# A change to a kernel

A Trainium2 kernel in raw Bass. Each change is traced through the code before it is run; then its result is given, and at the end why.

## The inputs

The reference program's inputs, by name, type and shape:

~~~text
L0_attn_hidden_states: float32 [8, 512, 128]
L0_attn_Wq: float32 [128, 128]
L0_attn_bq: float32 [128]
L0_attn_Wk: float32 [128, 128]
L0_attn_bk: float32 [128]
L0_attn_Wv: float32 [128, 128]
L0_attn_bv: float32 [128]
L0_attn_Wo: float32 [128, 128]
L0_attn_bo: float32 [128]
L0_attn_lambda_q1: float32 [16]
L0_attn_lambda_k1: float32 [16]
L0_attn_lambda_q2: float32 [16]
L0_attn_lambda_k2: float32 [16]
L0_attn_ln_w: float32 [128]
L0_attn_ln_b: float32 [128]
L0_ffn_W1: float32 [8, 128, 512]
L0_ffn_b1: float32 [8, 512]
L0_ffn_W2: float32 [8, 512, 128]
L0_ffn_b2: float32 [8, 128]
~~~

## The kernel

This version passes the check below. Parts that the changes do not touch are left out, as marked.

~~~python
import concourse.bass as bass
from concourse import mybir
from contextlib import ExitStack
F32 = mybir.dt.float32
BF16 = mybir.dt.bfloat16
I32 = mybir.dt.int32
ALU = mybir.AluOpType
ACT = mybir.ActivationFunctionType
AX = mybir.AxisListType
P = 128
B, S, D = 8, 512, 128
HEADS, HD = 8, 16
HALF = HEADS // 2
C = S // P
NT = B * C
EXP = 8
FF = 4 * D
FC = FF // P
FT = NT + (EXP * (P - 1)) // P
LAM_INIT = 0.8
OUT_SCALE = 1.0 - LAM_INIT
EPS = 1e-5
SCALE = 1.0 / HD ** 0.5
PARTS = 3
Q_PART = [0, 1, 2, 0, 1, 0]
K_PART = [0, 0, 0, 1, 1, 2]
MAX_ROW = len(Q_PART) * HD
KROWS = MAX_ROW + PARTS
VW = 32
STK = 3
PR = 8
# ... lines 32 to 62 stand in the diff
        at(qkv + 7 if b else -25.9, "project", b, 1)
        at(qkv + 5 if b else -25.6, "split", b, 0)
        at(qkv + 9 if b else -25.5, "split", b, 1)
        at(32 * b + LAG - 27.8 if b else FOLD_AT + 0.2, "values", b)
# ... lines 67 to 73 left out
        for grp in (2 * b, 2 * b + 1):
# ... lines 75 to 77 left out
            at(16 * grp + LAG + 22.2, "turn_o", grp)
        at(32 * b + LAG + 39.5, "norm_o", b)
        slack = Z_SLACK if b < B - 1 else 0
        at(32 * b + LAG + 43.8 + slack, "scale_o", b)
# ... lines 82 to 95 stand in the diff
        at(t - TT, "turn_tile", f)
        at(t, "hidden", f, 0)
        at(t + H1, "hidden", f, 1)
        at(t + D0, "down_first", f)
# ... lines 100 to 105 left out
    last = 32 * B + LAG
    at(last + 4.5, "gate")
    for b in range(B):
        at(last + FINISH_AT[b], "finish", b)
    return [s for _, _, s in sorted(steps)]
def gated_attention_moe(nc, x, wq, bq, wk, bk, wv, bv, wo, bo, lq1, lk1, lq2, lk2,
                        ln_w, ln_b, w1, b1, w2, b2, out):
# ... lines 113 to 128 stand in the diff
        def sb(name, shape, dt=F32):
            return ctx.enter_context(nc.sbuf_tensor(name, shape, dt))
        def bank(name):
            return ctx.enter_context(nc.psum_tensor(name, [P, 512], F32))
        def sem(name):
            return ctx.enter_context(nc.semaphore(name))
# ... lines 135 to 141 stand in the diff
        wk_sb = sb("wk_sb", [P, D])
        wv_sb = sb("wv_sb", [P, D])
        wo_sb = sb("wo_sb", [P, D])
        wqk = sb("wqk", [P, 2, D])
        qk_bias = sb("qk_bias", [P, 2])
# ... lines 147 to 158 left out
        wo_eff = sb("wo_eff", [P, D])
        bo_eff = sb("bo_eff", [P, D])
        table = sb("table", [P, (EXP + 1) * TW])
        w2_sb = sb("w2_sb", [P, (EXP + 1) * FF])
# ... lines 163 to 172 stand in the diff
        qs = sb("qs", [P, STK, HEADS, S], BF16)
        ks = sb("ks", [P, STK, HEADS, S], BF16)
        va = sb("va", [P, 2, C, HALF, VW])
        neg_max = sb("neg_max", [P, 2, HEADS * C])
# ... lines 177 to 179 left out
        ident_bf = sb("ident_bf", [P, P], BF16)
        ones_bf = sb("ones_bf", [PARTS, S], BF16)
        b1_rows = sb("b1_rows", [EXP * FC, P])
# ... lines 183 to 194 left out
        xin = s_sb
        v01 = sb("v01", [P, NT])
# ... lines 197 to 203 left out
        tile_end = sb("tile_end", [P, EXP])
        tile_base = sb("tile_base", [P, EXP])
        base = sb("base", [P, EXP])
        slot_f = sb("slot_f", [P, NT])
# ... lines 208 to 214 stand in the diff
        hT = sb("hT", [P, 2, 2 * FC, P])
        work = hT[:, :, :, :].rearrange("p a k n -> p (a k n)")
        cmp = work[:, 0:512]
# ... lines 218 to 223 stand in the diff
        pv_bank = bank("pv_bank")
        ring = [bank(f"ring{i}") for i in range(RING)]
        consts_ready = sem("consts_ready")
        iota_ready = sem("iota_ready")
# ... lines 228 to 233 stand in the diff
        folded = sem("folded")
        lnb_ready = sem("lnb_ready")
        qk_loaded = sem("qk_loaded")
        qk_folded = sem("qk_folded")
        bias_ready = sem("bias_ready")
        table_ready = sem("table_ready")
        x_loaded = [sem(f"x_loaded{b}") for b in range(B)]
# ... lines 241 to 247 stand in the diff
        high_ready = sem("high_ready")
        rest_ready = sem("rest_ready")
        mid_ready = sem("mid_ready")
        low_ready = sem("low_ready")
        stacked = [sem(f"stacked{i}") for i in range(STK)]
# ... lines 253 to 260 left out
        ones_stacked = sem("ones_stacked")
# ... lines 262 to 264 left out
        o_copied = sem("o_copied")
        attn_ready = sem("attn_ready")
        stats_o_ready = sem("stats_o_ready")
        rstd_o_ready = sem("rstd_o_ready")
# ... lines 269 to 281 stand in the diff
        y_ready = sem("y_ready")
        y_stored = [sem(f"y_stored{i}") for i in range(2)]
        gathered = [sem(f"gathered{b}") for b in range(B)]
        gate_ready = sem("gate_ready")
# ... lines 286 to 295 left out
        def finish(eng, ops, b, link):
            eng.wait_ge(gate_ready, b * GATE_STEPS // B + 1)
            eng.wait_ge(x_reloaded[b], 16)
            eng.wait_ge(s_ready, b + 1)
            tok = slice(C * b, C * b + C)
            link(ops.tensor_tensor(s_sb[:, tok, :], s_sb[:, tok, :], yg[:, tok, :], ALU.mult))
            return ops.tensor_tensor(s_sb[:, tok, :], s_sb[:, tok, :], x_again[:, tok, :], ALU.add)
        @block.sync
# ... lines 304 to 344 stand in the diff
                    sp.wait_ge(max_turned, grp + 1)
                    sp.dma_start(qs[MAX_ROW:KROWS, b % STK, g2 * HALF:(g2 + 1) * HALF, :],
                                 max_rows[:, g2, :]).then_inc(max_stacked, 16)
# ... lines 348 to 360 stand in the diff
                    sp.dma_start(pair[:, f % WB, :], table[:, bass.ds(e * TW, 2 * TW)]).then_inc(pair_loaded[f % WB], 16)
                elif kind == "store_tile":
                    f = s[1]
                    sp.wait_ge(y_ready, f + 1)
                    sp.dma_start(sorted_y[f * P:(f + 1) * P, :], y_sb[:, f % 2, :]).then_inc(y_stored[f % 2], 16)
                elif kind == "reload_x":
                    for i in range(WB):
                        sp.wait_ge(pair_loaded[i], 16 * len(range(i, FT, WB)))
                    for b in range(B):
                        sp.dma_start(x_again[:, C * b:C * b + C, :], x_v[b]).then_inc(x_reloaded[b], 16)
                elif kind == "finish":
                    b = s[1]
                    if b in POOL_FINISH:
                        sp.wait_ge(pool_out_ready, POOL_FINISH.index(b) + 1)
                    else:
                        sp.wait_ge(out_ready, DVE_FINISH.index(b) + 1)
                    sp.dma_start(out_v[b], s_sb[:, C * b:C * b + C, :]).then_inc(out_stored, 16)
            sp.wait_ge(out_stored, 16 * B)
        @block.gpsimd
        def _(pool):
            chain = [0]
            def link(ins):
                chain[0] += 1
                ins.then_inc(pool_chain, 1)
                pool.wait_ge(pool_chain, chain[0])
            g = nc.gpsimd
            link(g.memset(ident[:, :], 0.0))
            link(g.affine_select(out=ident[:, :], in_=ident[:, :], compare_op=ALU.not_equal, fill=1.0,
                                 base=0, pattern=[[-1, P]], channel_multiplier=1))
            link(g.memset(ones[:, :], 1.0))
# ... lines 391 to 412 stand in the diff
                    pool.wait_ge(rest_ready, n + 1)
                    if b >= 1:
                        pool.wait_ge(stacked[(b - 1) % STK], 12 * 16 * ((b - 1) // STK + 1))
                    g.tensor_copy(parts[:, i, 1, :], rest[:, i, :]).then_inc(mid_ready, 1)
                    pool.wait_ge(mid_ready, n + 1)
                    g.tensor_tensor(parts[:, i, 2, :], rest[:, i, :], parts[:, i, 1, :],
                                    ALU.subtract).then_inc(low_ready, 1)
                elif kind == "norm_o":
                    b = s[1]
                    pool.wait_ge(stats_o_ready, b + 1)
                    if b >= 1:
                        pool.wait_ge(z_ready, b)
                    link(g.tensor_scalar(var_eps_o[:, :], mv_o[:, :, 1], EPS, None, ALU.add))
# ... lines 426 to 446 stand in the diff
                            bass.IndirectOffsetOnAxis(ap=slot[:, t:t + 1], axis=0)).then_inc(gathered[t // C], 16)
# ... lines 448 to 480 stand in the diff
                elif kind == "project":
                    b, i = s[1:]
                    act.wait_ge(shared_filled, fills[s])
                    if b == 0:
                        act.wait_ge(qk_loaded, 16 * 4)
                    if b >= 1:
                        act.wait_ge(stacked[(b - 1) % STK], 12 * 16 * ((b - 1) // STK + 1))
                    a.activation(parts[:, i, 0, :], shared[:, :], ACT.Identity,
                                 bias=qk_bias[:, i:i + 1]).then_inc(high_ready, 1)
                elif kind == "split" and s[1] < 2:
                    b, i = s[1:]
                    act.wait_ge(rest_ready, 2 * b + i + 1)
                    a.activation(parts[:, i, 1, :], rest[:, i, :], ACT.Copy).then_inc(mid_ready, 1)
                elif kind == "exp":
# ... lines 495 to 498 left out
                    a.activation(probs[:, n % PR, :], exp_bank[n % 2][:, :], ACT.Exp,
                                 scale=SCALE).then_inc(exp_done, 1)
                elif kind == "copy_o":
                    grp = s[1]
                    act.wait_ge(pv_done, 4 * grp + 4)
                    if grp >= 2:
                        act.wait_ge(shared_filled, fills[("turn_o", grp - 2)])
                    a.activation(oT[:, grp % 2, :], pv_bank[:, :], ACT.Copy).then_inc(o_copied, 1)
                elif kind == "turn_z":
                    act.wait_ge(shared_filled, fills[s])
# ... lines 509 to 511 left out
                elif kind == "hidden" and s[2] == 0:
# ... lines 513 to 516 left out
                    for c in range(FC):
                        last = a.activation(hT[:, f % 2, c, :], shared[:, c * P:(c + 1) * P], ACT.Relu,
                                            bias=pair[:, f % WB, T_B1 + c:T_B1 + c + 1])
                    last.then_inc(hid_ready[0], 1)
                elif kind == "gate":
                    for b in range(B):
                        act.wait_ge(gathered[b], 16 * C)
                    for q in range(GATE_STEPS):
                        part = yg[:, NT // GATE_STEPS * q:NT // GATE_STEPS * (q + 1), :]
                        a.activation(part, part, ACT.Silu, scale=0.5).then_inc(gate_ready, 1)
        @block.vector
        def _(dve):
            v = nc.vector
            chain = [0]
            def link(ins):
                chain[0] += 1
                ins.then_inc(dve_chain, 1)
                dve.wait_ge(dve_chain, chain[0])
# ... lines 535 to 537 left out
            v.memset(va[:, :, :, :, HD:HD + 1], 1.0).then_inc(dve_consts, 1)
            def fold():
                dve.wait_ge(lam_dots, 64)
                link(v.tensor_tensor(lam_prod[:, :, :], lams[:, 0:2, :], lams[:, 2:4, :], ALU.mult))
                v.tensor_reduce(lam_dot[:, :], lam_prod[:, :, :], AX.X, ALU.add).then_inc(lam_dots, 1)
# ... lines 543 to 545 left out
                dve.wait_ge(small_loaded, 16 * SMALL)
                w = HALF * HD
                v.scalar_tensor_tensor(wv_eff[:, :], wv_sb[:, w:2 * w], neg_lam[:, 0:1], wv_sb[:, 0:w],
                                       ALU.mult, ALU.add)
# ... lines 550 to 568 stand in the diff
                                     iota[:, 1:16].unsqueeze(1).to_broadcast([P, NT, 15]), ALU.is_ge))
                link(v.tensor_reduce(n_abs[:, :], c3, AX.X, ALU.add))
                link(v.tensor_scalar(sign[:, :], v01[:, :], 0.0, 2.0, ALU.is_ge, ALU.mult))
                link(v.scalar_tensor_tensor(h[:, :], sign[:, :], -1.0, n_abs[:, :], ALU.add, ALU.mult))
# ... lines 573 to 579 left out
                v.tensor_reduce(count[:, :], onehot[:, :, :], AX.X, ALU.add).then_inc(count_ready, 1)
# ... lines 581 to 584 left out
            def make_slots(fill, shared):
                dve.wait_ge(shared_filled, fill)
# ... lines 587 to 593 left out
                v.scalar_tensor_tensor(base[:, :], tile_base[:, :], float(P), shared[:, 0:EXP],
                                       ALU.mult, ALU.add).then_inc(counts_read, 1)
                dve.wait_ge(counts_read, 1)
                dve.wait_ge(seen_ready, 1)
                link(v.tensor_tensor(base[:, :], base[:, :], seen[:, :, 0], ALU.subtract))
                link(v.tensor_tensor(seen[:, :, :], seen[:, :, :],
                                     base[:, :].unsqueeze(2).to_broadcast([P, EXP, NT]), ALU.add))
# ... lines 601 to 606 stand in the diff
                                     tile_base[:, 1:EXP].unsqueeze(1).to_broadcast([P, FT, EXP - 1]), ALU.is_ge))
                link(v.tensor_reduce(texp_f[:, :], c1, AX.X, ALU.add))
                v.tensor_copy(texp[:, :], texp_f[:, :]).then_inc(texp_ready, 1)
            for s in steps:
                kind = s[0]
                shared = ring[uses[s] % RING] if s in uses else None
                if kind == "stats":
                    b = s[1]
# ... lines 615 to 628 stand in the diff
                    if b >= 2:
                        dve.wait_ge(shared_filled, fills[("values", b - 2)])
                    v.tensor_copy(xT[:, b % 2, :], shared[:, :]).then_inc(xT_ready, 1)
                elif kind == "project":
                    b, i = s[1:]
                    dve.wait_ge(high_ready, 2 * b + i + 1)
                    if b >= 1:
                        dve.wait_ge(low_ready, 2 * b + i - 1)
                    v.scalar_tensor_tensor(rest[:, i, :], shared[:, :], qk_bias[:, i:i + 1], parts[:, i, 0, :],
                                           ALU.add, ALU.subtract).then_inc(rest_ready, 1)
                elif kind == "split" and s[1] < 2:
                    b, i = s[1:]
                    dve.wait_ge(mid_ready, 2 * b + i + 1)
                    v.tensor_tensor(parts[:, i, 2, :], rest[:, i, :], parts[:, i, 1, :],
                                    ALU.subtract).then_inc(low_ready, 1)
                elif kind == "values":
                    b = s[1]
                    dve.wait_ge(shared_filled, fills[s])
# ... lines 647 to 649 left out
                    v.tensor_tensor(va[:, b % 2, :, :, 0:HD],
                                    shared[:, 0:C * w].rearrange("p (c i d) -> p c i d", c=C, d=HD),
                                    bv_eff[:, :].rearrange("p (i d) -> p i d", d=HD).unsqueeze(1)
                                    .to_broadcast([P, C, HALF, HD]), ALU.add).then_inc(va_ready, 1)
# ... lines 654 to 679 left out
                elif kind == "b1":
                    dve.wait_ge(shared_filled, fills[s])
                    tab = table[:, :].rearrange("p (e w) -> p e w", e=EXP + 1)
                    rows = shared[:, 0:EXP * FC].rearrange("p (e c) -> p e c", c=FC)
                    v.tensor_copy(tab[:, 0:EXP, T_B1:T_B1 + FC], rows)
                    v.tensor_copy(tab[:, EXP, T_B1:T_B1 + FC], rows[:, 0, :]).then_inc(b1_ready, 1)
                elif kind == "turn_o":
# ... lines 687 to 695 left out
                    v.tensor_tensor(attn[:, b % 2, :, g2 * HALF * HD:(g2 + 1) * HALF * HD]
                                    .rearrange("p c (i d) -> p c i d", d=HD), o4[:, :, :, 0:HD],
                                    inv_sum[:, :].rearrange("p (c i) -> p c i", c=C).unsqueeze(3)
                                    .to_broadcast([P, C, HALF, HD]), ALU.mult).then_inc(attn_ready, 1)
                elif kind == "norm_o":
# ... lines 701 to 704 left out
                    for c in range(C):
                        last = v.bn_stats(stats_o[:, c, :], attn[:, b % 2, c, :])
                    link(last)
                    for c in range(C):
                        last = v.bn_aggr(mv_o[:, c, :], stats_o[:, c, :])
                    last.then_inc(stats_o_ready, 1)
                elif kind == "scale_o":
                    b = s[1]
                    dve.wait_ge(rstd_o_ready, b + 1)
                    if b >= 1:
                        dve.wait_ge(shared_filled, fills[("turn_z", b - 1)])
                    for c in range(C):
                        last = v.tensor_scalar(z[:, c, :], attn[:, b % 2, c, :], rstd_o[:, c:c + 1],
                                               shift_o[:, c:c + 1], ALU.mult, ALU.add)
                    last.then_inc(z_ready, 1)
# ... lines 720 to 731 stand in the diff
                                             w[:, :].rearrange("p (h d) -> p h d", d=HD))
                    last.then_inc(qk_folded, 1)
                elif kind == "fold":
                    fold()
# ... lines 736 to 743 stand in the diff
                    elif s[1] == 1:
                        make_slots(fills[s], shared)
                    else:
                        tile_experts()
                elif kind == "turn_tile":
                    f = s[1]
                    dve.wait_ge(shared_filled, fills[s])
                    if f >= 2:
                        dve.wait_ge(shared_filled, fills[("hidden", f - 2, 1)])
                    v.tensor_copy(xsT[:, f % 2, :], shared[:, 0:P]).then_inc(xsT_ready, 1)
                elif kind == "hidden" and s[2] == 1:
                    f = s[1]
                    dve.wait_ge(shared_filled, fills[s])
                    if f >= 2:
                        dve.wait_ge(shared_filled, fills[("down", f - 2)])
                    for c in range(FC):
                        last = v.tensor_scalar(hT[:, f % 2, FC + c, :], shared[:, c * P:(c + 1) * P],
                                               pair[:, f % WB, TW + T_B1 + c:TW + T_B1 + c + 1], 0.0,
                                               ALU.add, ALU.max)
                    last.then_inc(hid_ready[1], 1)
                elif kind == "down":
                    f = s[1]
                    dve.wait_ge(shared_filled, fills[s])
                    if f >= 2:
                        dve.wait_ge(y_stored[f % 2], 16 * (f // 2))
                    v.tensor_tensor(y_sb[:, f % 2, :], shared[:, 0:D], pair[:, f % WB, T_B2:T_B2 + D],
                                    ALU.add).then_inc(y_ready, 1)
# ... lines 771 to 773 left out
        def _(pe):
            t = nc.tensor
            def free(use):
                if use >= RING:
                    pe.wait_ge(*reader[use - RING])
            reader = {}
            for s, use in uses.items():
                kind = s[0]
                reader[use] = {
# ... lines 783 to 786 left out
                    "b1": lambda: (b1_ready, 1),
                    "turn_o": lambda: (attn_ready, s[1] + 1),
                    "turn_z": lambda: (zT_ready, s[1] + 1),
# ... lines 790 to 795 stand in the diff
                    "hidden": lambda: (hid_ready[s[2]], s[1] + 1),
                }[kind]()
            pe.wait_ge(consts_ready, 1)
            for s in steps:
                kind = s[0]
# ... lines 801 to 807 stand in the diff
                    last.then_inc(shared_filled, 1)
                elif kind == "bias_o":
                    pe.wait_ge(folded, 1)
                    free(uses[s])
                    t.matmul(shared[:, 0:D], lnb_wide[:, :], wo_sb[:, :], start=True, stop=True).then_inc(shared_filled, 1)
                elif kind == "project":
# ... lines 814 to 819 left out
                    t.matmul(shared[:, :], wqk[:, i, :], xT[:, b % 2, :], start=True, stop=True).then_inc(shared_filled, 1)
                elif kind == "values":
# ... lines 822 to 826 left out
                    for c in range(C):
                        last = t.matmul(shared[:, c * w:(c + 1) * w], xT[:, b % 2, c * P:(c + 1) * P], wv_eff[:, :],
                                        start=True, stop=True)
                    last.then_inc(shared_filled, 1)
                elif kind == "score":
# ... lines 832 to 834 left out
                    if col == 0:
                        pe.wait_ge(stacked[b % STK], 12 * 16 * (b // STK + 1))
# ... lines 837 to 865 left out
                elif kind == "pv":
# ... lines 867 to 874 left out
                    for i in range(HALF):
                        last = t.matmul(pv_bank[VW * i:VW * (i + 1), :], va[:, b % 2, kc, i, :],
                                        probs[:, (4 * n4 + i) % PR, :], start=(kc == 0), stop=(kc == C - 1))
                    last.then_inc(pv_done, 1)
                elif kind == "turn_o":
# ... lines 880 to 882 left out
                    for c in range(C):
                        last = t.transpose(shared[:, c * P:(c + 1) * P], oT[:, grp % 2, c * P:(c + 1) * P], ident[:, :])
                    last.then_inc(shared_filled, 1)
                elif kind == "turn_z":
                    pe.wait_ge(z_ready, s[1] + 1)
                    free(uses[s])
                    for c in range(C):
                        last = t.transpose(shared[:, c * P:(c + 1) * P], z[:, c, :], ident[:, :])
                    last.then_inc(shared_filled, 1)
                elif kind == "project_o":
                    pe.wait_ge(zT_ready, s[1] + 1)
                    free(uses[s])
                    for c in range(C):
                        last = t.matmul(shared[:, c * D:(c + 1) * D], zT[:, c * P:(c + 1) * P], wo_eff[:, :],
                                        start=True, stop=True)
                    last.then_inc(shared_filled, 1)
                elif kind == "route" and s[1] == 1:
                    pe.wait_ge(count_ready, 1)
# ... lines 901 to 911 stand in the diff
                        pe.wait_ge(pair_loaded[f % WB], 16 * (f // WB + 1))
                        pe.wait_ge(xsT_ready, f + 1)
                    free(uses[s])
                    for c in range(FC):
                        o = j * TW + T_W1 + c * P
                        last = t.matmul(shared[:, c * P:(c + 1) * P], pair[:, f % WB, o:o + P], xsT[:, f % 2, :],
                                        start=True, stop=True)
                    last.then_inc(shared_filled, 1)
                elif kind in ("down_first", "down"):
                    f = s[1]
                    half = int(kind == "down")
# ... lines 923 to 925 left out
                    pe.wait_ge(hid_ready[half], f + 1)
                    if half == 0:
                        free(uses[s])
                    for k in ks_of:
                        last = t.matmul(shared[:, 0:D], hT[:, f % 2, k, :], w2_sb[:, bass.ds(w2_at[k - FC * half], D)],
                                        start=(k == 0), stop=(k == 2 * FC - 1))
                    if half == 1:
                        last.then_inc(shared_filled, 1)
# ... lines 934 to 954 left out
~~~

## The check

Each version is built for the chip and then run in the instruction-level simulator with its race detector on. The run must end, and the outputs must be finite and agree with the reference within bounds. A version can fail by a data race, a semaphore race, a deadlock, NaN or inf, wrong values, a read of memory that it has not written, or a refusal by the build. The simulator fills memory that was never written with NaN and refuses most reads of bytes that still belong to an earlier tile.

## Change 1, to the kernel above

~~~diff
--- before.py
+++ after.py
@@ -32,31 +32,40 @@
 T_B2, T_W1, T_B1 = 0, D, D + FF
 TW = D + FF + FC
 LAG = 24
-FFN_FIRST = 48.6
-FFN_PACE = 4.0
+FFN_FIRST = 26.0
+FFN_PACE = 5.0
 H1, D0, D1 = 1.01, 3.0, 4.0
 TT = 1.3
-STATS_AT = (-31, -30.9, -27.5, -26.5, -26.4, -26.3, -25.4, -25.3)
-NORM_AT = (-30, -29.8, -25.2, -25.19, -25.18, -25.17, -25.16, -25.15)
+STATS_AT = (-31, -30.9, -30.5, -28.5, -27.5, -25.1, -25.0, -24.9)
+SHIFT_AT = (-30.7, -30.3, -28.6, -27.4, -25.05, -24.95, -24.85, -24.8)
+NORM_AT = (-30, -29.8, -28.4, -26.2, -24.9, -24.7, -24.75, -24.6)
+POOL_NORM = (6, 7)
 QKV_AT = (-27, 4, 40, 72, 104, 136, 168, 200)
 GATHER_PACE = 3.9
 EXP_OFF, PV_OFF = 0.2, 3.5
 Z_SLACK = 4
-FOLD_AT = 12
+FOLD_AT = 20
 GATE_STEPS = 4
 POOL_FINISH = (5, 6)
 DVE_FINISH = tuple(b for b in range(B) if b not in POOL_FINISH)
 FINISH_AT = (8.1, 8.2, 12.1, 12.2, 14.5, 8.1, 8.2, 18)
-ROUTE_AT = (5.5, 10.5, 16.5)
+ROUTE_AT = (-22, -21, -20)
+ROWS_AT = (-19, -18.9, -18.8, -18.7)
+INVERT_AT = -18
+EXPERTS_AT = tuple(-22.5 + 0.05 * e for e in range(EXP))
+ROW_GROUPS = 4
 RING = 3
 WB = 3
+XS = 3
 def schedule():
     steps = []
     def at(time, *step):
         steps.append((time, len(steps), step))
     for b in range(B):
         at(STATS_AT[b], "stats", b)
+        at(SHIFT_AT[b], "shift", b)
         at(NORM_AT[b], "norm", b)
+        at(NORM_AT[b] + 0.01, "store_xn", b)
         qkv = QKV_AT[b]
         at(qkv, "transpose_x", b)
         at(qkv + 3 if b else -26, "project", b, 0)
@@ -82,14 +91,19 @@
         at(32 * b + LAG + 46.3 + slack, "turn_z", b)
         at(32 * b + LAG + 49.3 + slack, "project_o", b)
     at(-29.7, "fold_qk")
-    at(0.5, "load_experts")
+    for e in range(EXP):
+        at(EXPERTS_AT[e], "load_expert", e)
+    at(EXPERTS_AT[-1] + 0.01, "ones")
     at(FOLD_AT, "fold")
     at(FOLD_AT + 0.1, "bias_o")
-    at(30.3, "b1")
-    at(31.3, "table")
+    at(FOLD_AT + 0.5, "b1")
+    at(FOLD_AT + 0.6, "table")
     for i in range(3):
         at(ROUTE_AT[i], "route", i)
-    at(ROUTE_AT[1], "scatter")
+    at(ROWS_AT[0] - 0.1, "tokens")
+    for q in range(ROW_GROUPS):
+        at(ROWS_AT[q], "rows", q)
+    at(INVERT_AT, "invert")
     t = FFN_FIRST
     for f in range(FT):
         at(t - 6, "load_tile", f)
@@ -113,16 +127,16 @@
     steps = schedule()
     uses, fills = {}, {}
     for s in steps:
-        if s == ("route", 1) or s[0] in ("transpose_x", "project", "values", "turn_max", "turn_o", "turn_z",
+        if s == ("route", 1) or s[0] in ("invert", "transpose_x", "project", "values", "turn_max", "turn_o", "turn_z",
                                          "project_o", "bias_o", "b1", "turn_tile", "down_first", "hidden"):
             uses[s] = len(set(uses.values()))
         elif s[0] == "down":
             uses[s] = uses[("down_first", s[1])]
         if s in uses and s[0] != "down_first":
             fills[s] = len(fills) + 1
-    x_v = x.rearrange("b (c p) d -> b p c d", p=P)
-    out_v = out.rearrange("b (c p) d -> b p c d", p=P)
-    sorted_x = nc.dram_tensor("sorted_x", (FT * P, D), F32, kind="Internal").ap()
+    x_v = x.rearrange("b (p c) d -> b p c d", c=C)
+    out_v = out.rearrange("b (p c) d -> b p c d", c=C)
+    xn_rows = nc.dram_tensor("xn_rows", (NT * P, D), F32, kind="Internal").ap()
     sorted_y = nc.dram_tensor("sorted_y", (FT * P, D), F32, kind="Internal").ap()
     ctx = ExitStack()
     with ctx:
@@ -135,7 +149,8 @@
         ident = sb("ident", [P, P])
         before = sb("before", [P, P])
         ones = sb("ones", [P, P])
-        iota_i = sb("iota_i", [P, 40], I32)
+        iota_bf = sb("iota_bf", [P, P], BF16)
+        row_of = sb("row_of", [P, 1])
         iota = sb("iota", [P, 40])
         neg_half = sb("neg_half", [P, C])
         wq_sb = sb("wq_sb", [P, D])
@@ -163,10 +178,10 @@
         xn = sb("xn", [P, NT, D])
         yg = xn
         stats = sb("stats", [P, C, 6])
-        mv = sb("mv", [P, 2, C, 2])
-        var_eps = sb("var_eps", [P, C])
-        rstd = sb("rstd", [P, 2, C])
-        shift = sb("shift", [P, 2, C])
+        mv = sb("mv", [P, NT, 2])
+        var_eps = sb("var_eps", [P, NT])
+        rstd = sb("rstd", [P, NT])
+        shift = sb("shift", [P, NT])
         xT = sb("xT", [P, 2, S])
         parts = sb("parts", [P, 2, PARTS, S], BF16)
         rest = sb("rest", [P, 2, S])
@@ -208,7 +223,8 @@
         slot = sb("slot", [P, NT], I32)
         texp_f = sb("texp_f", [P, FT])
         texp = sb("texp", [P, FT], I32)
-        xs = sb("xs", [P, 2, D])
+        inverse = sb("inverse", [P, FT], I32)
+        xs = sb("xs", [P, XS, D])
         xsT = sb("xsT", [P, 2, P])
         pair = sb("pair", [P, WB, 2 * TW])
         x_again = table[:, 0:NT * D].rearrange("p (t d) -> p t d", d=D)
@@ -218,6 +234,17 @@
         onehot = work[:, 512:768].rearrange("p (e t) -> p e t", e=EXP)
         seen = work[:, 768:1024].rearrange("p (e t) -> p e t", e=EXP)
         zeros = work[:, 1024:1024 + EXP * NT]
+        in_tile = work[:, 1280:1280 + NT * FT // 2].bitcast(BF16).rearrange("p (t f) -> p t f", f=FT)
+        slot_row_i = work[:, 1904:1904 + NT].bitcast(I32)
+        slot_tile_i = work[:, 1936:1936 + NT].bitcast(I32)
+        slot_row = work[:, 1968:1968 + NT]
+        slot_tile = work[:, 2000:2000 + NT]
+        iota_i = work[:, 1280:1280 + P].bitcast(I32)
+        row_of_i = work[:, 1408:1409].bitcast(I32)
+        flat_pair = pair[:, :, :].rearrange("p a w -> p (a w)")
+        at_row = flat_pair[:, 0:NT * P // 2].bitcast(BF16).rearrange("p (t r) -> p t r", r=P)
+        token = (flat_pair[:, NT * P // 2:NT * P // 2 + NT * FT].bitcast(BF16)
+                 .rearrange("p (t k f) -> p t k f", k=2, f=FT))
         y_sb = sb("y_sb", [P, 2, D])
         score_bank = [bank("score0"), bank("score1")]
         exp_bank = [bank("exp0"), bank("exp1")]
@@ -228,6 +255,7 @@
         dve_consts = sem("dve_consts")
         small_loaded = sem("small_loaded")
         expert_loaded = sem("expert_loaded")
+        shift_ready = sem("shift_ready")
         b1_loaded = sem("b1_loaded")
         lam_dots = sem("lam_dots")
         lam_exps = sem("lam_exps")
@@ -241,7 +269,7 @@
         x_reloaded = [sem(f"x_reloaded{b}") for b in range(B)]
         stats_ready = sem("stats_ready")
         rstd_ready = sem("rstd_ready")
-        xn_ready = sem("xn_ready")
+        xn_ready = [sem(f"xn_ready{b}") for b in range(B)]
         shared_filled = sem("shared_filled")
         counts_read = sem("counts_read")
         xT_ready = sem("xT_ready")
@@ -269,13 +297,15 @@
         z_ready = sem("z_ready")
         zT_ready = sem("zT_ready")
         s_ready = sem("s_ready")
-        sorted_zeroed = sem("sorted_zeroed")
+        xn_stored = sem("xn_stored")
         slots_ready = sem("slots_ready")
+        at_row_ready = sem("at_row_ready")
+        token_ready = sem("token_ready")
+        inverse_ready = sem("inverse_ready")
         count_ready = sem("count_ready")
         seen_ready = sem("seen_ready")
         texp_ready = sem("texp_ready")
-        scattered = sem("scattered")
-        tile_loaded = [sem(f"tile_loaded{i}") for i in range(2)]
+        tile_loaded = [sem(f"tile_loaded{i}") for i in range(XS)]
         pair_loaded = [sem(f"pair_loaded{i}") for i in range(WB)]
         xsT_ready = sem("xsT_ready")
         hid_ready = [sem(f"hid_ready{j}") for j in range(2)]
@@ -304,41 +334,48 @@
         def _(sp):
             def load_x(b):
                 sp.dma_start(xin[:, C * b:C * b + C, :], x_v[b]).then_inc(x_loaded[b], 16)
-            load_x(0)
-            sp.dma_start(wq_sb[:, :], wq).then_inc(qk_loaded, 16)
-            sp.dma_start(wk_sb[:, :], wk).then_inc(qk_loaded, 16)
-            load_x(1)
-            for i, v in enumerate((bq, bk)):
-                sp.dma_start(qk_bias[:, i:i + 1], v.rearrange("(h d) -> d h", d=HD),
-                             allow_slow_non_contiguous=True).then_inc(qk_loaded, 16)
-            for b in range(2, 5):
+            for b in range(B):
                 load_x(b)
             sp.dma_start(wv_sb[:, :], wv).then_inc(small_loaded, 16)
             sp.dma_start(bv_sb[:, :], row(bv).to_broadcast([P, D])).then_inc(small_loaded, 16)
-            for b in range(5, B):
-                load_x(b)
             sp.dma_start(wo_sb[:, :], wo).then_inc(small_loaded, 16)
             sp.dma_start(bo_sb[:, :], row(bo).to_broadcast([P, D])).then_inc(small_loaded, 16)
             sp.dma_start(lnw_sb[:, :], ln_w.rearrange("(p a) -> p a", a=1)).then_inc(small_loaded, 16)
             sp.dma_start(lnb_sb[:, :], ln_b.rearrange("(p a) -> p a", a=1)).then_inc(small_loaded, 16)
-            sp.wait_ge(dve_consts, 1)
-            sp.dma_start(sorted_x.rearrange("(f p) d -> p f d", p=P),
-                         zeros[:, 0:D].unsqueeze(1).to_broadcast([P, FT, D])).then_inc(sorted_zeroed, 16)
-            for i in range(STK):
-                sp.dma_start(ks[MAX_ROW:KROWS, i, :, :],
-                             ones_bf[:, :].unsqueeze(1).to_broadcast([PARTS, HEADS, S])).then_inc(ones_stacked, 16)
+            tab = table[:, :].rearrange("p (e w) -> p e w", e=EXP + 1)
+            w2_tab = w2_sb[:, :].rearrange("p (e c n) -> p e c n", c=FC, n=D)
+            def stack(queue, b, j):
+                i, half = divmod(j, 2)
+                dst, order = ((qs, Q_PART), (ks, K_PART))[i]
+                for blk in range(3 * half, 3 * half + 3):
+                    queue.dma_start(dst[blk * HD:(blk + 1) * HD, b % STK, :, :],
+                                    parts[:, i, order[blk], :]).then_inc(stacked[b % STK], 16)
             for s in steps:
                 kind = s[0]
                 if kind == "stack":
                     b, j = s[1:]
-                    i, half = divmod(j, 2)
-                    sp.wait_ge(low_ready, 2 * b + i + 1)
+                    sp.wait_ge(low_ready, 2 * b + j // 2 + 1)
                     if b >= STK:
                         sp.wait_ge(exp_done, 32 * (b - STK + 1))
-                    dst, order = ((qs, Q_PART), (ks, K_PART))[i]
-                    for blk in range(3 * half, 3 * half + 3):
-                        sp.dma_start(dst[blk * HD:(blk + 1) * HD, b % STK, :, :],
-                                     parts[:, i, order[blk], :]).then_inc(stacked[b % STK], 16)
+                    stack(sp, b, j)
+                elif kind == "store_xn":
+                    b = s[1]
+                    sp.wait_ge(xn_ready[b], 1)
+                    sp.dma_start(xn_rows.rearrange("(p t) d -> p t d", t=NT)[:, C * b:C * b + C, :],
+                                 xn[:, C * b:C * b + C, :]).then_inc(xn_stored, 16)
+                elif kind == "ones":
+                    sp.wait_ge(dve_consts, 1)
+                    for slot_b in range(STK):
+                        sp.dma_start(ks[MAX_ROW:KROWS, slot_b, :, :],
+                                     ones_bf[:, :].unsqueeze(1).to_broadcast([PARTS, HEADS, S])).then_inc(ones_stacked, 16)
+                elif kind == "load_expert":
+                    e = s[1]
+                    for dst_e in (e,) if e else (0, EXP):
+                        sp.dma_start(tab[:, dst_e, T_W1:T_W1 + FF], w1[e]).then_inc(expert_loaded, 16)
+                        sp.dma_start(tab[:, dst_e, T_B2:T_B2 + D],
+                                     b2[e:e + 1].to_broadcast([P, D])).then_inc(expert_loaded, 16)
+                        sp.dma_start(w2_tab[:, dst_e, :, :],
+                                     w2[e].rearrange("(c p) n -> p c n", p=P)).then_inc(expert_loaded, 16)
                 elif kind == "turn_max":
                     grp = s[1]
                     b, g2 = divmod(grp, 2)
@@ -348,13 +385,10 @@
                 elif kind == "load_tile":
                     f = s[1]
                     if f == 0:
-                        sp.wait_ge(scattered, 16 * NT)
                         sp.wait_ge(texp_ready, 1)
+                        sp.wait_ge(inverse_ready, 1)
                         sp.wait_ge(table_ready, 1)
                         sp.wait_ge(b1_ready, 1)
-                    if f >= 2:
-                        sp.wait_ge(xsT_ready, f - 1)
-                    sp.dma_start(xs[:, f % 2, :], sorted_x[f * P:(f + 1) * P, :]).then_inc(tile_loaded[f % 2], 16)
                     if f >= WB:
                         sp.wait_ge(y_ready, f - WB + 1)
                     e = sp.value_load(texp[0:1, f:f + 1], min_val=0, max_val=EXP - 1)
@@ -391,22 +425,41 @@
             link(g.affine_select(out=before[:, :], in_=ones[:, :], compare_op=ALU.is_gt, fill=0.0,
                                  base=0, pattern=[[1, P]], channel_multiplier=-1))
             g.memset(neg_half[:, :], -0.5).then_inc(consts_ready, 1)
-            link(g.iota(iota_i[:, :], pattern=[[1, 40]], base=0, channel_multiplier=0))
-            g.tensor_copy(iota[:, :], iota_i[:, :]).then_inc(iota_ready, 1)
+            link(g.iota(iota_i, pattern=[[1, P]], base=0, channel_multiplier=0))
+            g.tensor_copy(iota_bf[:, :], iota_i)
+            g.tensor_copy(iota[:, :], iota_i[:, 0:40])
+            link(g.iota(row_of_i, pattern=[[0, 1]], base=0, channel_multiplier=NT))
+            g.tensor_copy(row_of[:, :], row_of_i).then_inc(iota_ready, 1)
             for s in steps:
                 kind = s[0]
-                if kind == "norm":
-                    b = s[1]
-                    if b == 0:
-                        pool.wait_ge(consts_ready, 1)
+                if kind == "stats":
+                    b = s[1]
+                    tok = slice(C * b, C * b + C)
                     pool.wait_ge(stats_ready, b + 1)
-                    if b >= 2:
-                        pool.wait_ge(xn_ready, b - 1)
-                    link(g.tensor_scalar(var_eps[:, :], mv[:, b % 2, :, 1], EPS, None, ALU.add))
-                    link(g.tensor_tensor(rstd[:, b % 2, :], var_eps[:, :], neg_half[:, :], ALU.pow))
-                    link(g.tensor_scalar(shift[:, b % 2, :], mv[:, b % 2, :, 0], -1.0, None, ALU.mult))
-                    g.tensor_tensor(shift[:, b % 2, :], shift[:, b % 2, :], rstd[:, b % 2, :],
-                                    ALU.mult).then_inc(rstd_ready, 1)
+                    link(g.tensor_scalar(var_eps[:, tok], mv[:, tok, 1], EPS, None, ALU.add))
+                    g.tensor_tensor(rstd[:, tok], var_eps[:, tok], neg_half[:, :], ALU.pow).then_inc(rstd_ready, 1)
+                elif kind == "norm" and s[1] in POOL_NORM:
+                    b = s[1]
+                    pool.wait_ge(shift_ready, b + 1)
+                    for t in range(C * b, C * b + C):
+                        last = g.tensor_scalar(xn[:, t, :], xin[:, t, :], rstd[:, t:t + 1], shift[:, t:t + 1],
+                                               ALU.mult, ALU.add)
+                    last.then_inc(xn_ready[b], 1)
+                elif kind == "table":
+                    pool.wait_ge(expert_loaded, 16 * 3 * (EXP + 1))
+                    tab = table[:, :].rearrange("p (e w) -> p e w", e=EXP + 1)
+                    g.tensor_tensor(tab[:, 0:EXP, T_B2:T_B2 + D], tab[:, 0:EXP, T_B2:T_B2 + D],
+                                    tab[:, 1:EXP + 1, T_B2:T_B2 + D], ALU.add).then_inc(table_ready, 1)
+                elif kind == "load_tile":
+                    f = s[1]
+                    if f == 0:
+                        pool.wait_ge(inverse_ready, 1)
+                        pool.wait_ge(xn_stored, 16 * B)
+                    if f >= XS:
+                        pool.wait_ge(xsT_ready, f - XS + 1)
+                    pool.indirect_dma_start(
+                        xs[:, f % XS, :], None, xn_rows,
+                        bass.IndirectOffsetOnAxis(ap=inverse[:, f:f + 1], axis=0)).then_inc(tile_loaded[f % XS], 16)
                 elif kind == "split" and s[1] >= 2:
                     b, i = s[1:]
                     n = 2 * b + i
@@ -426,21 +479,13 @@
                     link(g.tensor_tensor(rstd_o[:, :], var_eps_o[:, :], neg_half[:, :], ALU.pow))
                     link(g.tensor_scalar(shift_o[:, :], mv_o[:, :, 0], -1.0, None, ALU.mult))
                     g.tensor_tensor(shift_o[:, :], shift_o[:, :], rstd_o[:, :], ALU.mult).then_inc(rstd_o_ready, 1)
-                elif kind == "scatter":
-                    pool.wait_ge(sorted_zeroed, 16)
-                    pool.wait_ge(slots_ready, 1)
-                    pool.wait_ge(xn_ready, B)
-                    for t in range(NT):
-                        pool.indirect_dma_start(
-                            sorted_x, bass.IndirectOffsetOnAxis(ap=slot[:, t:t + 1], axis=0),
-                            xn[:, t, :], None).then_inc(scattered, 16)
                 elif kind == "finish" and s[1] in POOL_FINISH:
                     finish(pool, g, s[1], link).then_inc(pool_out_ready, 1)
                 elif kind == "gather":
                     if s[1] == 0:
                         for i in range(2):
                             pool.wait_ge(y_stored[i], 16 * len(range(i, FT, 2)))
-                        pool.wait_ge(scattered, 16 * NT)
+                        pool.wait_ge(slots_ready, 1)
                     for t in range(C * s[1], C * s[1] + C):
                         pool.indirect_dma_start(
                             yg[:, t, :], None, sorted_y,
@@ -448,33 +493,26 @@
         @block.scalar
         def _(act):
             a = nc.scalar
+            act.dma_start(wq_sb[:, :], wq).then_inc(qk_loaded, 16)
+            act.dma_start(wk_sb[:, :], wk).then_inc(qk_loaded, 16)
+            for i, vec in enumerate((bq, bk)):
+                act.dma_start(qk_bias[:, i:i + 1], vec.rearrange("(h d) -> d h", d=HD),
+                              allow_slow_non_contiguous=True).then_inc(qk_loaded, 16)
             act.dma_start(lams[:, 0, :], row(lq1).to_broadcast([P, HD])).then_inc(lam_dots, 16)
             act.dma_start(lams[:, 1, :], row(lq2).to_broadcast([P, HD])).then_inc(lam_dots, 16)
             act.dma_start(lams[:, 2, :], row(lk1).to_broadcast([P, HD])).then_inc(lam_dots, 16)
             act.dma_start(lams[:, 3, :], row(lk2).to_broadcast([P, HD])).then_inc(lam_dots, 16)
-            def load_experts():
-                tab = table[:, :].rearrange("p (e w) -> p e w", e=EXP + 1)
-                act.dma_start(b1_rows[:, :], b1.rearrange("e (c p) -> (e c) p", p=P)).then_inc(b1_loaded, 16)
-                for e0, n in ((0, EXP), (EXP, 1)):
-                    act.dma_start(tab[:, e0:e0 + n, T_B2:T_B2 + D],
-                                  b2[0:n].unsqueeze(0).to_broadcast([P, n, D])).then_inc(expert_loaded, 16)
-                    act.dma_start(tab[:, e0:e0 + n, T_W1:T_W1 + FF],
-                                  w1[0:n].rearrange("e p n -> p e n")).then_inc(expert_loaded, 16)
-                    act.dma_start(w2_sb[:, e0 * FF:(e0 + n) * FF].rearrange("p (m n) -> p m n", n=D),
-                                  w2[0:n].rearrange("e (c p) n -> p (e c) n", p=P)).then_inc(expert_loaded, 16)
+            act.dma_start(b1_rows[:, :], b1.rearrange("e (c p) -> (e c) p", p=P)).then_inc(b1_loaded, 16)
             for s in steps:
                 kind = s[0]
                 shared = ring[uses[s] % RING] if s in uses else None
-                if kind == "norm":
-                    b = s[1]
-                    act.wait_ge(rstd_ready, b + 1)
-                    for c in range(C):
-                        last = a.activation(xn[:, C * b + c, :], xin[:, C * b + c, :], ACT.Identity,
-                                            bias=shift[:, b % 2, c:c + 1], scale=rstd[:, b % 2, c:c + 1])
-                    last.then_inc(xn_ready, 1)
-                elif kind == "load_experts":
-                    act.wait_ge(stacked[0], 12 * 16)
-                    load_experts()
+                if kind == "norm" and s[1] not in POOL_NORM:
+                    b = s[1]
+                    act.wait_ge(shift_ready, b + 1)
+                    for t in range(C * b, C * b + C):
+                        last = a.activation(xn[:, t, :], xin[:, t, :], ACT.Identity,
+                                            bias=shift[:, t:t + 1], scale=rstd[:, t:t + 1])
+                    last.then_inc(xn_ready[b], 1)
                 elif kind == "fold":
                     act.wait_ge(lam_dots, 65)
                     a.activation(lam_exp[:, :], lam_dot[:, :], ACT.Exp).then_inc(lam_exps, 1)
@@ -550,19 +588,14 @@
                 v.scalar_tensor_tensor(bv_eff[:, :], bv_sb[:, w:2 * w], neg_lam[:, 0:1], bv_sb[:, 0:w],
                                        ALU.mult, ALU.add)
                 link(v.tensor_scalar(wo_eff[:, :], wo_sb[:, :], lnw_sb[:, 0:1], OUT_SCALE, ALU.mult, ALU.mult))
-                dve.wait_ge(consts_ready, 1)
-                v.tensor_copy(ident_bf[:, :], ident[:, :])
                 v.tensor_scalar(lnb_wide[:, :], ones[:, :], lnb_sb[:, 0:1], OUT_SCALE,
                                 ALU.mult, ALU.mult).then_inc(folded, 1)
-            def build_table():
-                dve.wait_ge(expert_loaded, 16 * 6)
-                tab = table[:, :].rearrange("p (e w) -> p e w", e=EXP + 1)
-                v.tensor_tensor(tab[:, 0:EXP, T_B2:T_B2 + D], tab[:, 0:EXP, T_B2:T_B2 + D],
-                                tab[:, 1:EXP + 1, T_B2:T_B2 + D], ALU.add).then_inc(table_ready, 1)
             def count_groups():
-                dve.wait_ge(xn_ready, B)
                 dve.wait_ge(iota_ready, 1)
-                link(v.tensor_tensor(v01[:, :], xn[:, :, 0], xn[:, :, 1], ALU.add))
+                two = cmp[:, 0:2 * NT].rearrange("p (t k) -> p t k", k=2)
+                link(v.tensor_tensor(two, xin[:, :, 0:2], rstd[:, :].unsqueeze(2).to_broadcast([P, NT, 2]), ALU.mult))
+                link(v.tensor_tensor(two, two, shift[:, :].unsqueeze(2).to_broadcast([P, NT, 2]), ALU.add))
+                link(v.tensor_tensor(v01[:, :], two[:, :, 0], two[:, :, 1], ALU.add))
                 link(v.scalar_tensor_tensor(v_abs[:, :], v01[:, :], -1.0, v01[:, :], ALU.mult, ALU.max))
                 c3 = cmp[:, 0:NT * 15].rearrange("p (t k) -> p t k", k=15)
                 link(v.tensor_tensor(c3, v_abs[:, :].unsqueeze(2).to_broadcast([P, NT, 15]),
@@ -601,6 +634,21 @@
                 link(v.tensor_tensor(seen[:, :, :], seen[:, :, :], onehot[:, :, :], ALU.mult))
                 link(v.tensor_reduce(slot_f[:, :], seen[:, :, :].rearrange("p e t -> p t e"), AX.X, ALU.add))
                 v.tensor_copy(slot[:, :], slot_f[:, :]).then_inc(slots_ready, 1)
+                dve.wait_ge(slots_ready, 1)
+                v.tensor_scalar(slot_row_i, slot[:, :], P - 1, None, ALU.bitwise_and)
+                link(v.tensor_scalar(slot_tile_i, slot[:, :], 7, None, ALU.logical_shift_right))
+                v.tensor_copy(slot_row, slot_row_i)
+                link(v.tensor_copy(slot_tile, slot_tile_i))
+            def find_tokens():
+                link(v.tensor_tensor(in_tile, slot_tile.unsqueeze(2).to_broadcast([P, NT, FT]),
+                                     iota[:, 0:FT].unsqueeze(1).to_broadcast([P, NT, FT]), ALU.is_equal))
+                v.tensor_tensor(token[:, :, 0, :], in_tile,
+                                iota[:, 0:NT].unsqueeze(2).to_broadcast([P, NT, FT]), ALU.mult)
+                v.tensor_scalar(token[:, :, 1, :], in_tile, row_of[:, 0:1], None, ALU.mult).then_inc(token_ready, 1)
+            def find_rows(q):
+                for t in range(NT // ROW_GROUPS * q, NT // ROW_GROUPS * (q + 1)):
+                    last = v.tensor_scalar(at_row[:, t, :], iota_bf[:, :], slot_row[:, t:t + 1], None, ALU.is_equal)
+                last.then_inc(at_row_ready, 1)
             def tile_experts():
                 c1 = cmp[:, 0:FT * (EXP - 1)].rearrange("p (f e) -> p f e", e=EXP - 1)
                 link(v.tensor_tensor(c1, iota[:, 0:FT].unsqueeze(2).to_broadcast([P, FT, EXP - 1]),
@@ -615,14 +663,19 @@
                     dve.wait_ge(x_loaded[b], 16)
                     if b >= 1:
                         dve.wait_ge(stats_ready, b)
-                    if b >= 2:
-                        dve.wait_ge(rstd_ready, b - 1)
                     for c in range(C):
                         last = v.bn_stats(stats[:, c, :], xin[:, C * b + c, :])
                     link(last)
                     for c in range(C):
-                        last = v.bn_aggr(mv[:, b % 2, c, :], stats[:, c, :])
+                        last = v.bn_aggr(mv[:, C * b + c, :], stats[:, c, :])
                     last.then_inc(stats_ready, 1)
+                elif kind == "shift":
+                    b = s[1]
+                    tok = slice(C * b, C * b + C)
+                    dve.wait_ge(rstd_ready, b + 1)
+                    dve.wait_ge(stats_ready, b + 1)
+                    v.scalar_tensor_tensor(shift[:, tok], mv[:, tok, 0], -1.0, rstd[:, tok],
+                                           ALU.mult, ALU.mult).then_inc(shift_ready, 1)
                 elif kind == "transpose_x":
                     b = s[1]
                     dve.wait_ge(shared_filled, fills[s])
@@ -720,12 +773,14 @@
                 elif kind == "project_o":
                     b = s[1]
                     dve.wait_ge(shared_filled, fills[s])
-                    dve.wait_ge(xn_ready, b + 1)
+                    dve.wait_ge(xn_ready[b], 1)
                     if b == 0:
                         dve.wait_ge(bias_ready, 1)
                     v.tensor_tensor(s_sb[:, C * b:C * b + C, :], shared[:, :].rearrange("p (c n) -> p c n", c=C),
                                     bo_eff[:, :].unsqueeze(1).to_broadcast([P, C, D]), ALU.add).then_inc(s_ready, 1)
                 elif kind == "fold_qk":
+                    dve.wait_ge(consts_ready, 1)
+                    v.tensor_copy(ident_bf[:, :], ident[:, :])
                     dve.wait_ge(qk_loaded, 16 * 4)
                     for i, w in enumerate((wq_sb, wk_sb)):
                         last = v.tensor_copy(wqk[:, i, :].rearrange("p (d h) -> p h d", d=HD),
@@ -736,8 +791,13 @@
                 elif kind == "bias_o":
                     dve.wait_ge(shared_filled, fills[s])
                     v.tensor_tensor(bo_eff[:, :], shared[:, 0:D], bo_sb[:, :], ALU.add).then_inc(bias_ready, 1)
-                elif kind == "table":
-                    build_table()
+                elif kind == "tokens":
+                    find_tokens()
+                elif kind == "rows":
+                    find_rows(s[1])
+                elif kind == "invert":
+                    dve.wait_ge(shared_filled, fills[s])
+                    v.tensor_copy(inverse[:, :], shared[:, 0:FT]).then_inc(inverse_ready, 1)
                 elif kind == "route":
                     if s[1] == 0:
                         count_groups()
@@ -790,6 +850,7 @@
                     "project_o": lambda: (s_ready, s[1] + 1),
                     "bias_o": lambda: (bias_ready, 1),
                     "route": lambda: (counts_read, 1),
+                    "invert": lambda: (inverse_ready, 1),
                     "turn_tile": lambda: (xsT_ready, s[1] + 1),
                     "down_first": lambda: (y_ready, s[1] + 1),
                     "down": lambda: (y_ready, s[1] + 1),
@@ -801,7 +862,7 @@
                 shared = ring[uses[s] % RING] if s in uses else None
                 if kind == "transpose_x":
                     b = s[1]
-                    pe.wait_ge(xn_ready, b + 1)
+                    pe.wait_ge(xn_ready[b], 1)
                     free(uses[s])
                     for c in range(C):
                         last = t.transpose(shared[:, c * P:(c + 1) * P], xn[:, C * b + c, :], ident[:, :])
@@ -901,11 +962,21 @@
                     free(uses[s])
                     t.matmul(shared[:, 0:EXP], before[:, :], count[:, :], start=True, stop=True)
                     t.matmul(shared[:, EXP:2 * EXP], ones[:, :], count[:, :], start=True, stop=True).then_inc(shared_filled, 1)
+                elif kind == "invert":
+                    pe.wait_ge(token_ready, 1)
+                    free(uses[s])
+                    for q in range(ROW_GROUPS):
+                        pe.wait_ge(at_row_ready, q + 1)
+                        for tok in range(NT // ROW_GROUPS * q, NT // ROW_GROUPS * (q + 1)):
+                            for k in range(2):
+                                last = t.matmul(shared[:, 0:FT], at_row[:, tok, :], token[:, tok, k, :],
+                                                start=(tok == 0 and k == 0), stop=(tok == NT - 1 and k == 1))
+                    last.then_inc(shared_filled, 1)
                 elif kind == "turn_tile":
                     f = s[1]
-                    pe.wait_ge(tile_loaded[f % 2], 16 * (f // 2 + 1))
-                    free(uses[s])
-                    t.transpose(shared[:, 0:P], xs[:, f % 2, :], ident[:, :]).then_inc(shared_filled, 1)
+                    pe.wait_ge(tile_loaded[f % XS], 16 * (f // XS + 1))
+                    free(uses[s])
+                    t.transpose(shared[:, 0:P], xs[:, f % XS, :], ident[:, :]).then_inc(shared_filled, 1)
                 elif kind == "hidden":
                     f, j = s[1:]
                     if j == 0:
~~~

### Trace

1. Diff by hunk.
   - Constants: `FFN_FIRST` 48.6 to 26.0, `FFN_PACE` 4.0 to 5.0, `FOLD_AT` 12 to 20, route times, new `XS = 3`.
   - Schedule: new steps shift, store_xn, load_expert, ones, tokens, rows, invert; b1 and table move to 20.5 and 20.6.
   - Uses: `invert` takes a ring bank. `x_v`/`out_v` give partition p the tokens p*4+c. `xn_rows` replaces `sorted_x`.
   - SBUF: `iota_bf`, `row_of`, `inverse`; `mv`, `var_eps`, `rstd`, `shift` get NT columns; `xs` gets 3 slots; new views lie in `hT` and `pair`.
   - Semaphores: shift_ready, `xn_ready[b]`, xn_stored, at_row_ready, token_ready, inverse_ready; sorted_zeroed and scattered go.
   - SP: expert loads, xn stores; the tile load leaves. Pool: rstd, norm of 6 and 7, table add, indirect tile gather. ACT: early weight loads. DVE: shift, router from `xin`, inversion. PE: invert matmuls.

2. Do the views fit? FT = 32 + 1016//128 = 39. `work` has 2*8*128 = 2048 floats. `in_tile` takes 1280 to 1904, the four slot views end at 2032, and `zeros` ends at 1280. `pair` has 3*1288 = 3864 floats; `at_row` takes 0 to 2048 and `token` 2048 to 3296. `iota_i` and `row_of_i` lie under `in_tile`, but DVE waits `iota_ready` in `count_groups` before `find_tokens`. They fit.

3. Can a pair load overwrite `at_row` or `token` too soon? PE reads both, its last matmul raises `shared_filled`, DVE copies `inverse`, and SP's first tile does `sp.wait_ge(inverse_ready, 1)` before any pair DMA. The hidden writes into `hT` come after `pair_loaded`, so after `inverse_ready` and `texp_ready` too. Closed.

4. Is the inverse exact? Row values p*32 carry at most seven significant bits and t is at most 31, so bf16 holds them. The 64 matmuls form one group, `start` only at tok 0, k 0. Unfilled slots get 0, a valid row of `xn_rows`. Row p*32+t matches the store's `"(p t) d -> p t d"`. The bitwise ops work on int32 views of a slot number. Values look right.

5. Waits for the moved data. `expert_loaded` totals 6 + 7*3 = 27 DMAs, and Pool waits 16*3*9 = 432. The `b1` columns start at 640, outside the W1 columns 128 to 640. The gather waits `xn_stored` at 128 for eight stores, and later tiles wait `xsT_ready` at f-2 for the slot. `ident_bf` moves earlier, before `qk_folded`. The `consts_ready` wait of fold moves with it to an earlier DVE step, so reading `ones` stays ordered.

6. Unlinked Pool copies: does `iota_ready` cover `iota_bf`? Each Q7 core takes its instructions in FIFO order and an instruction completes when all eight cores are done, as the Trainium skill's GPSIMD reference has it, so completion of the later copy covers the earlier ones. `row_of_i` is linked before it is read.

7. First tile and early waits. SP meets load_tile 0 at 26-6 = 20.0 and waits for b1 (20.5) and table (20.6). Those run on PE, DVE and Pool. Pool's own load_tile 0 at 20.0 waits only `inverse_ready` and `xn_stored`, both much earlier. No printed step from 20.0 to 20.6 on those engines needs a later SP step. The times of turn_max are left out. No cycle shows here.

8. The ring under the new pace. PE's `free` does `pe.wait_ge(*reader[use - RING])` with RING = 3. A down_first and its down share one use, whose reader is `(y_ready, s[1] + 1)`, raised only after down has been issued. So if three new uses fall between down_first(f) and down(f) in PE's order, the third waits for a y that needs a later PE instruction. Are there such windows?

9. Times: t = 26 + 5f, down_first at t+3, and down at t+4 by `D1` (the line that places down, and the advance of t, are left out; `D1 = 4.0` and `FFN_PACE` are the names for them). With pace 4, turn_tile(f+1) fell at t+2.7, outside the window. Now it falls at t+5-1.3 = t+3.7, inside every window. Only two more are needed.
   - First trip, f=0: window 29 to 30 holds turn_tile 29.7; no other printed use. Fine.
   - f=2: 39 to 40 holds turn_tile 39.7 and transpose_x(2) at 40. Two, fine.
   - Last trip, f=38: 219 to 220 has none printed.

10. Middle trip f=9: t = 71, down_first 74.0, down 75.0.
   - turn_z(0): 0 + 24 + 46.3 + 4 = 74.3.
   - turn_tile(10): 76 - 1.3 = 74.7.
   - project(3, 0): `QKV_AT[3]` + 3 = 72 + 3 = 75.

   The tie at 75.0 is broken by `len(steps)` in `steps.append((time, len(steps), step))`. The project was added in the batch loop, before the FFN loop, so it sorts before down(9). All the numbers here are exact except 74.3, which is far from any tie.

11. Uses: down_first(9) is n, turn_z(0) n+1, turn_tile(10) n+2, project(3,0) n+3. The third needs the bank of n and waits `y_ready >= 10`. `y_ready` reaches 10 only through DVE's `down` step for f=9, which waits `shared_filled` at the fill of down(9). PE issues that matmul after the project it is stuck at. PE's queue cannot step past a semaphore wait, so nothing breaks the cycle. The `free` call of project is in the left-out lines 814 to 819; every printed ring user has one, and without it the project would overwrite an open down group.

12. Is that an isolated accident? f=29: t = 171, window 174 to 175. turn_o(8) is at 16*8 + 24 + 22.2 = 174.2, turn_tile(30) at 174.7, and project(6,1) at 168 + 7 = 175, again before down(29) by insertion. A second cycle of the same form. The old pace of 4 divided the 32-step batch period, so uses met the windows at fixed phases; 5 does not, so they drift into them.

13. Remaining places. `x_again` overwrites `table` only after all pair loads, waited one by one. The gather into `yg` follows `y_stored`, and PE's last transpose of `xn` at 200 precedes down(38) in PE order. Token order inside a batch is permuted alike for input, output and `x_again`; the printed attention lines show no mask. `s_sb` is overwritten by project_o long after DVE's router read `xin`.

14. Weighing: the data path of the inversion holds. The schedule does not: PE should wait on `y_ready` for a tile whose down is later in its own queue, first at f=9. It depends on the unseen advance of t being one `FFN_PACE` per tile and on down sitting at t + D1, which the names make likely. The forecast is a run that stops with PE, DVE and then the others waiting for ever.

Verdict before the run: it deadlocks (chance of passing: 24 in 100).

### Result

The version deadlocked.

~~~text
DeadlockException: Deadlock detected!
simulate(): machine quiescent with 9 timeline(s) still parked — deadlock:
  Core 0: DVE waits for ACT, ACT waits for PE, PE waits for DVE.
  Core 0: DVE is stuck at I-3322 (EventSemaphore, just before kernel.py:690): high_ready (Sem144) is 6 and must be >= 7. ACT I-1804 (Activation, kernel.py:526) would add 1, but comes 1 instruction after I-1803, where ACT is stuck; 9 more instructions would add to it.
  Core 0: ACT is stuck at I-1803 (EventSemaphore, just before kernel.py:526): shared_filled (Sem141) is 64 and must be >= 65. PE I-5890 (Matmult, kernel.py:881) would add 1, but PE is stuck at it; 175 more instructions would add to it.
  Core 0: PE is stuck at I-5890 (Matmult, kernel.py:881): y_ready (Sem187) is 9 and must be >= 10. DVE I-3326 (TensorTensor, kernel.py:829) would add 1, but comes 3 instructions after I-3322, where DVE is stuck; 29 more instructions would add to it.
  Core 0: SP is stuck at I-393 (DMACopy, kernel.py:399): y_ready (Sem187) is 9 and must be >= 10. DVE I-3326 (TensorTensor, kernel.py:829) would add 1, but comes 3 instructions after I-3322, where DVE is stuck; 29 more instructions would add to it.
  Core 0: PL is stuck at I-1193 (EventSemaphore, just before kernel.py:469): rest_ready (Sem145) is 6 and must be >= 7. DVE I-3323 (TensorScalarPtr, kernel.py:690) would add 1, but comes 1 instruction after I-3322, where DVE is stuck; 9 more instructions would add to it.
~~~

## Trying a fix

Steps 10 and 11 found this fault: PE's y_ready, 9 of 10, is project(3, 0) awaiting down(9). DVE's high_ready 7 and ACT's shared_filled 65 stand behind it. A repair must shorten every window; moving D0 keeps the new pace and also cures step 12's case.

~~~diff
--- before.py
+++ after.py
@@ -35,5 +35,5 @@
 FFN_FIRST = 26.0
 FFN_PACE = 5.0
-H1, D0, D1 = 1.01, 3.0, 4.0
+H1, D0, D1 = 1.01, 3.99, 4.0
 TT = 1.3
 STATS_AT = (-31, -30.9, -30.5, -28.5, -27.5, -25.1, -25.0, -24.9)
~~~

turn_tile(f+1), at t+3.7, and the turn_z and turn_o of the two bad windows now precede down_first. Among printed ring uses only one at a whole time can fall between t+3.99 and t+4, and two would still be safe. The hid_ready wait is unchanged, and only PE acts on down_first. The left-out times of turn_max and w2_at's lines are a small risk; a later fault that the deadlock hid, in the gathers or finish, is the larger one. Chance of passing: 85 in 100.

The patched version passed the check.

The run confirms that a later `down_first` cures the deadlock, and the check found no second fault behind it; the patched version was not run on a chip. "must shorten every window" is too strong: a window with two new uses is safe, and moving other uses would also do. The patch keeps the pace but gives up the earlier place of the first half of `down`. Nothing in the code enforces the limit of two.

## Why change 1 failed

A ring use may stay open over two later uses, not three. `down_first(f)` and `down(f)` share one, and only the later step leads to its reader's count. The rule comes from the code's `reader[use - RING]`. Before the change, pace 4 kept `turn_tile` out of the window.

A chip should hang too (not run): the waits cannot be met, which the Trainium skill's hang page lists as a cause, and TensorE pulls only weight loads ahead, its matmuls staying in order.

The trace in hindsight. Steps 8 to 11 decided it. The message closes the cycle through ACT and DVE's `project` step, before DVE reaches the `down` step that step 11 names; by the code that later link would hold too.

Step 9 says that `turn_tile(f+1)` falls "inside every window"; f=38 is the exception, since no next tile exists, and its own last bullet finds that window empty. A side remark is false too. Step 10 says "exact except 74.3"; 76 - 1.3 = 74.7 is not exact in binary either. The tie at 75.0, which matters, is exact.

The message fits two guesses: that `down` stands at t + D1 with t advancing by one pace, and that the unseen part of `project` calls `free`, since the matmul at which PE is stuck waits for `y_ready` 10. Step 12's second cycle at f=29 was not reached; the patched version lacks it, since of the uses named there its window of 174.99 to 175 holds only `project` (6, 1). Step 7 left the times of `turn_max` unseen; the patched version ran to its end with them.

To carry over. When timing constants of a static schedule change, sort the uses of the shared ring around every allocation held open across two steps: with three banks, a third new use between `down_first` and `down` waits on its own queue's later instruction. Include ties, which insertion order breaks.
